# A change to a kernel

A Trainium2 kernel in Tile for eight cores. Each change is traced through the code before it is run; then its result is given, and at the end why.

## The inputs

From the reference program:

~~~python
kernel_name = 'mk_decoder_preln_d1_seqx_r4_a5c9f9'
~~~

The reference program's inputs, by name, type and shape, before any split over the cores:

~~~text
x: bfloat16 [16, 256, 256]
ctx_1024: bfloat16 [16, 256, 256]
L0_attn_w_qkv: bfloat16 [256, 768]
L0_attn_w_out: bfloat16 [256, 256]
L0_attn_b_out: bfloat16 [256]
L0_xattn_ln_media_w: bfloat16 [256]
L0_xattn_ln_media_b: bfloat16 [256]
L0_xattn_ln_lat_w: bfloat16 [256]
L0_xattn_ln_lat_b: bfloat16 [256]
L0_xattn_Wq: bfloat16 [256, 512]
L0_xattn_Wk: bfloat16 [256, 512]
L0_xattn_Wv: bfloat16 [256, 512]
L0_xattn_Wout: bfloat16 [512, 256]
L0_ffn_Wm: bfloat16 [256, 256]
L0_ffn_bm: bfloat16 [256]
L0_ffn_expert_emb: bfloat16 [32, 16]
L0_ffn_W1: bfloat16 [16, 32, 128]
L0_ffn_b1: bfloat16 [16, 128]
L0_ffn_W2: bfloat16 [16, 128, 32]
L0_ffn_b2: bfloat16 [16, 32]
L0_ffn_Wo: bfloat16 [256, 256]
L0_ffn_bo: bfloat16 [256]
~~~

## The kernel

This version passes the check below. Lines that stand in the diff are not repeated here, as marked.

~~~python
import contextlib
import numpy as np
from concourse import bass, mybir
from concourse.kernels.custom_comms.operand import DstId, remote_transfer
from concourse.libnrt import (
    TRN2_NUM_CORES_PER_NODE as NODE,
    PhysicalAddress,
    get_dma_mask_from_physical,
    logical_to_physical_core_id,
)
BF = mybir.dt.bfloat16
F32 = mybir.dt.float32
ALU = mybir.AluOpType
ACTF = mybir.ActivationFunctionType
AX = mybir.AxisListType
BIG = 1.0e9
EPS = 1e-5
RMAX = 1.0e18
RMIN = 1.0e-18
def input_shard_spec():
    sh = (("core_a", "core_b", "hbm"), None, None)
    return {"x": sh, "ctx_1024": sh}
def _const_arrays():
    cb = np.zeros((128, 256), np.float32)
    cb[:, 0:128] = np.eye(128)
    for hp in range(4):
        for e in range(16):
            a = e // 4
            cb[32 * hp + e, 128 + 32 * a:128 + 32 * a + 32] = 1.0
    bits = np.ascontiguousarray((cb.view(np.uint32) >> 16).astype(np.uint16))
    theta = 1.0 / 10000.0 ** (np.arange(0, 16, 2, dtype=np.float32) / np.float32(16))
    ang = np.outer(np.arange(256, dtype=np.float32), theta.astype(np.float32))
    cos = np.concatenate([np.cos(ang)] * 2, -1)
    sin = np.concatenate([-np.sin(ang), np.sin(ang)], -1)
    cf = np.zeros((128, 88 + 128), np.float32)
    for j in range(2):
        cf[:, 16 * j:16 * j + 16] = cos[j::2]
        cf[:, 32 + 16 * j:32 + 16 * j + 16] = sin[j::2]
    for hp in range(4):
        for e in range(16):
            for b in range(4):
                cf[32 * hp + e, 64 + b] = 1.0 if e % 4 == b else 0.0
                cf[32 * hp + e, 68 + b] = 0.0 if e % 4 == b else -BIG
    cf[:, 72:88] = -1e-6 * np.arange(16)
    cf[:, 88:216] = bits.view(np.float32)
    return cf
def kernel(tc, ins, outs):
    nc = tc.nc
    cf_d = nc.inline_tensor(_const_arrays(), name="cftab")
    with contextlib.ExitStack() as es:
        pool = lambda n, b, **k: es.enter_context(tc.tile_pool(name=n, bufs=b, **k))
        cp = pool("const", 1)
# ... lines 53 to 61 stand in the diff
            n = int(np.prod(shape[1:]))
            ap = ap[:, 0:n]
            if len(shape) == 3:
                ap = ap.rearrange("p (a b) -> p a b", a=shape[1])
            elif len(shape) == 4:
                ap = ap.rearrange("p (a b c) -> p a b c", a=shape[1], b=shape[2])
            return ap
        def bg():
            return big.tile([128, 2, 512], F32, name="bgt", tag="bgt")
        def mm(out, l, r, start=True, stop=True):
            nc.tensor.matmul(out, l, r, start=start, stop=stop)
        def wload(name, src, shape, q=None):
            t = cp.tile(shape, BF, name=name)
            (q or nc.sync).dma_start(out=t[:], in_=src)
            return t
        cf = cp.tile([128, 216], F32, name="cf")
        x_sb = [wload("x0", ins["x"][0].rearrange("(p j) d -> p j d", j=2), [128, 2, 256])]
        nc.scalar.dma_start(out=cf[:], in_=cf_d[:])
        x_sb.append(wload("x1i", ins["x"][1].rearrange("(p j) d -> p j d", j=2), [128, 2, 256]))
        wqkv = wload("wqkv", ins["L0_attn_w_qkv"].rearrange("(c p) n -> p c n", p=128), [128, 2, 768], nc.scalar)
        c_sb = [wload(f"c{b}", ins["ctx_1024"][b].rearrange("(p j) d -> p j d", j=2), [128, 2, 256]) for b in range(2)]
        ident = cf[:, 88:152].bitcast(BF)
        selA = cf[:, 152:216].bitcast(BF)
        vec = cp.tile([128, 4, 32], BF, name="vec")
        vf = vec[:].rearrange("p a d -> p (a d)")
        nc.vector.memset(vec[:], 0.0)
        wout = wload("wout", ins["L0_attn_w_out"].rearrange("(c p) n -> p c n", p=128), [128, 2, 256], nc.scalar)
        bout = wload("bout", ins["L0_attn_b_out"][:].unsqueeze(0), [1, 256], nc.scalar)
        for i, n in enumerate(["L0_xattn_ln_media_w", "L0_xattn_ln_media_b", "L0_xattn_ln_lat_w", "L0_xattn_ln_lat_b", "L0_ffn_bm"]):
            nc.sync.dma_start(out=vf[2 * i:2 * i + 2, :], in_=ins[n].rearrange("(c p) -> c p", p=128))
        wk = wload("wk", ins["L0_xattn_Wk"].rearrange("(c p) n -> p c n", p=128), [128, 2, 512])
        wv = wload("wv", ins["L0_xattn_Wv"].rearrange("(c p) n -> p c n", p=128), [128, 2, 512])
        wq = wload("wq", ins["L0_xattn_Wq"].rearrange("(c p) n -> p c n", p=128), [128, 2, 512])
        wo2 = wload("wo2", ins["L0_xattn_Wout"].rearrange("(c p) n -> p c n", p=128), [128, 4, 256])
        wm = wload("wm", ins["L0_ffn_Wm"].rearrange("(c p) n -> p c n", p=128), [128, 2, 256])
        embD = cp.tile([128, 64], BF, name="embD")
        nc.vector.memset(embD[:], 0.0)
        for a in range(4):
            nc.sync.dma_start(out=embD[32 * a:32 * a + 32, 16 * a:16 * a + 16], in_=ins["L0_ffn_expert_emb"][:, :])
        w1 = cp.tile([128, 4, 128], BF, name="w1")
        w2 = cp.tile([128, 4, 4, 32], BF, name="w2")
        w2v = ins["L0_ffn_W2"].rearrange("(a b) i o -> b i a o", b=4)
        b1r = cp.tile([128, 128], BF, name="b1r")
        nc.vector.memset(b1r[:], 0.0)
        b2bd = cp.tile([128, 128], BF, name="b2bd")
        nc.vector.memset(b2bd[:], 0.0)
        for a in range(4):
            nc.sync.dma_start(out=b1r[32 * a:32 * a + 16], in_=ins["L0_ffn_b1"][:, :])
        for a in range(4):
            nc.sync.dma_start(out=w1[32 * a:32 * a + 32], in_=ins["L0_ffn_W1"][4 * a:4 * a + 4].rearrange("b d i -> d b i"))
        for b in range(4):
            nc.sync.dma_start(out=w2[:, b], in_=w2v[b])
        wo = wload("wo", ins["L0_ffn_Wo"].rearrange("(c p) n -> p c n", p=128), [128, 2, 256])
# ... lines 115 to 122 stand in the diff
            nc.gpsimd.memset(q[:].bitcast(F32), 0.0)
            qz_.append(q)
            v = cp.tile([128, 2, 16, 17], BF, name=f"va{b}")
            nc.gpsimd.memset(v[:, :, :, 16:17], 1.0)
            va_.append(v)
            v = cp.tile([128, 4, 8, 65], BF, name=f"xv{b}")
# ... lines 129 to 135 stand in the diff
        ones_r = cp.tile([1, 128], BF, name="ones_r")
        nc.gpsimd.memset(ones_r[:], 1.0)
        vecT = cp.tile([128, 16], F32, name="vecT")
        b1m = cp.tile([128, 4, 128], BF, name="b1m")
# ... lines 140 to 155 stand in the diff
        def stats(src, j, mv):
# ... lines 157 to 163 stand in the diff
            ve = wp.tile([128, 2], F32, name="ve", tag="ve" + tag)
            nc.vector.tensor_scalar(ve[:], mv[:, :, 1], 1.0 + EPS if double else 1.0, EPS * EPS if double else EPS, op0=ALU.mult, op1=ALU.add)
            rs = wp.tile([128, 2], F32, name="rs", tag="rs" + tag)
            nc.gpsimd.tensor_tensor(rs[:], ve[:], nhalf[:, 0:2], op=ALU.pow)
# ... lines 168 to 174 stand in the diff
            return pt
# ... lines 176 to 191 stand in the diff
                t1 = wp.tile([128, 32, 16], F32, name="t1", tag="t1")
                t2 = wp.tile([128, 32, 16], F32, name="t2", tag="t2")
                p3 = pqk.rearrange("p (h d) -> p h d", d=16)
                cs = cf[:, 16 * j:16 * j + 16].unsqueeze(1)
                sn = cf[:, 32 + 16 * j:48 + 16 * j].unsqueeze(1)
                nc.vector.tensor_tensor(t1[:], p3, cs.to_broadcast([128, 32, 16]), op=ALU.mult)
                nc.vector.tensor_tensor(t2[:, :, 0:8], p3[:, :, 8:16], sn[:, :, 0:8].to_broadcast([128, 32, 8]), op=ALU.mult)
                nc.vector.tensor_tensor(t2[:, :, 8:16], p3[:, :, 0:8], sn[:, :, 8:16].to_broadcast([128, 32, 8]), op=ALU.mult)
                qo = qz[:, j].rearrange("p (y w) -> p y w", y=2)[:, :, 0:256].rearrange("p y (r t d) -> p y r t d", r=8, d=16)[:, :, :, 0, :]
                nc.vector.tensor_tensor(qo, t1[:, 0:16].rearrange("p (r y) d -> p y r d", y=2), t2[:, 0:16].rearrange("p (r y) d -> p y r d", y=2), op=ALU.add)
# ... lines 202 to 214 stand in the diff
            nc.any.tensor_copy(kT[:], pk)
            s.update(qT=qT, kT=kT)
        def new_P():
            return wp.tile([128, 8192], BF, name="P", tag="P")
        def attn_scores(b, P):
            qT, kT = S[b]["qT"], S[b]["kT"]
            for c in range(2):
                for r2 in range(2):
                    for kt in range(2):
                        t = bg()
                        for ri in range(2):
                            r = 2 * r2 + ri
# ... lines 227 to 239 stand in the diff
        def attn_scores_safe(b, P):
            qT, kT = S[b]["qT"], S[b]["kT"]
            Pv = P[:].rearrange("p (k h q) -> p k h q", k=2, h=16)
# ... lines 243 to 276 stand in the diff
            s = S[b]
# ... lines 278 to 284 stand in the diff
        def x_kv(b, half):
# ... lines 286 to 292 stand in the diff
                        mm(pk[:, mi, :], wk[:, c, 128 * m:128 * m + 128], kv[:, c, 256 * half:256 * half + 256], c == 0, c == 1)
# ... lines 294 to 327 stand in the diff
                        t = bg()
                        for ki in range(2):
                            kt = 2 * k2 + ki
# ... lines 331 to 356 stand in the diff
            s["x2"] = x2
        def bad_flag():
            rcf = RC[:].rearrange("p b j h -> p (b j h)")
            mx = wp.tile([128, 2], F32, name="fmx", tag="fmx")
            nc.vector.tensor_reduce(mx[:, 0:1], rcf, axis=AX.X, op=ALU.max)
            nc.vector.tensor_reduce(mx[:, 1:2], rcf, axis=AX.X, op=ALU.min)
            g1 = wp.tile([128, 1], F32, name="fg1", tag="fg1")
# ... lines 364 to 370 stand in the diff
            return fl
# ... lines 372 to 383 stand in the diff
                    nc.scalar.activation(hT[:, c2, :], ph, ACTF.Identity, bias=vecT[:, 8 + c2:9 + c2])
                else:
                    nc.vector.tensor_scalar(hT[:, c2, :], ph, vecT[:, 8 + c2:9 + c2], None, op0=ALU.add)
            t4 = wp.tile([128, 8, 256], BF, name="t4", tag="t4")
            t4v = t4[:].rearrange("p (c hp) t -> p hp c t", c=2)
# ... lines 389 to 395 stand in the diff
            B3 = [128, 16, 16]
            L = wp.tile(B3, F32, name="L", tag="L", bufs=1)
            nc.vector.tensor_tensor(L[:], pl, cf[:, 72:88].unsqueeze(1).to_broadcast(B3), op=ALU.add)
            m1 = wp.tile([128, 16], F32, name="m1", tag="m1")
            nc.vector.tensor_reduce(m1[:], L[:], axis=AX.X, op=ALU.max)
            m1b = m1[:].unsqueeze(2).to_broadcast(B3)
            U = wp.tile([128, 2, 2, 8, 32], BF, name="U", tag="U")
            def U_(k, w):
                return U[:, :, k, :, 16 * w:16 * w + 16]
            def v4(ap):
                return ap.rearrange("p (j h) e -> p j h e", j=2)
            Lm = wp.tile(B3, F32, name="Lm", tag="Lm", bufs=1)
            oh1 = wp.tile(B3, F32, name="oh1", tag="oh1", bufs=1)
            nc.vector.tensor_tensor(oh1[:], L[:], m1b, op=ALU.is_equal)
            nc.vector.scalar_tensor_tensor(Lm[:], oh1[:], -3.0e38, L[:], op0=ALU.mult, op1=ALU.add)
            m2 = wp.tile([128, 16], F32, name="m2", tag="m2")
            nc.vector.tensor_reduce(m2[:], Lm[:], axis=AX.X, op=ALU.max)
            oh2 = wp.tile(B3, F32, name="oh2", tag="oh2", bufs=1)
            nc.vector.tensor_tensor(oh2[:], Lm[:], m2[:].unsqueeze(2).to_broadcast(B3), op=ALU.is_equal)
            E = wp.tile(B3, F32, name="E", tag="E", bufs=1)
            nc.gpsimd.tensor_tensor(E[:], L[:], m1b, op=ALU.subtract)
# ... lines 417 to 423 stand in the diff
            rs = wp.tile([128, 16], F32, name="rsm", tag="rsm")
            nc.vector.reciprocal(rs[:], sm[:])
            nc.vector.tensor_tensor(E[:], E[:], rs[:].unsqueeze(2).to_broadcast(B3), op=ALU.mult)
            for k, oh in ((0, oh1), (1, oh2)):
                nc.gpsimd.tensor_copy(U_(k, 0), v4(oh[:]))
                nc.vector.tensor_tensor(U_(k, 1), v4(oh[:]), v4(E[:]), op=ALU.mult)
            wa = wp.tile([128, 8, 2, 2, 4], F32, name="wa", tag="wa")
# ... lines 431 to 437 stand in the diff
                        nc.tensor.transpose(pu[:, hh, k, 128 * j:128 * j + 128], U[:, j, k, 4 * hh:4 * hh + 4, :].rearrange("p h e -> p (h e)"), ident)
# ... lines 439 to 547 stand in the diff
~~~

## The check

Each version is built for the chip and then run in the instruction-level simulator with its race detector on. The run must end, and the outputs must be finite and agree with the reference within bounds. A version can fail by a data race, a semaphore race, a deadlock, NaN or inf, wrong values, a read of memory that it has not written, or a refusal by the build. The simulator fills memory that was never written with NaN and refuses most reads of bytes that still belong to an earlier tile. Tile gives a tile its slot at its first write; tiles of one tag take their slots in the order in which the code first writes them, while other ready work may be reordered; a deadlock over slots is found when the kernel is built.

## Change 1, to the kernel above

~~~diff
--- before.py
+++ after.py
@@ -53,9 +53,9 @@
         wp = pool("work", 2)
         rp = pool("res", 2)
         big = pool("big", 2, space=bass.MemoryType.PSUM)
-        mmp = pool("mm", 4, space=bass.MemoryType.PSUM)
-        def ps(shape, dt=F32):
-            t = mmp.tile([128, 512], F32, name="mmt", tag="mmt")
+        mmp = pool("mm", 2, space=bass.MemoryType.PSUM)
+        def ps(g, shape, dt=F32):
+            t = mmp.tile([128, 512], F32, name=f"mm{g}", tag=f"mm{g}")
             ap = t[:]
             if dt == BF:
                 ap = ap.bitcast(BF)
@@ -115,8 +115,9 @@
         for a in range(4):
             nc.sync.dma_start(out=b2bd[32 * a + 16:32 * a + 32, 32 * a:32 * a + 32], in_=ins["L0_ffn_b2"][:, :])
         bo = wload("bo", ins["L0_ffn_bo"][:].unsqueeze(0), [1, 256])
-        nhalf = cp.tile([128, 16], F32, name="nhalf")
-        nc.gpsimd.memset(nhalf[:], -0.5)
+        nhalf = cp.tile([128, 17], F32, name="nhalf")
+        nc.gpsimd.memset(nhalf[:, 0:16], -0.5)
+        nc.gpsimd.memset(nhalf[:, 16:17], -1.0)
         qz_, va_, xv_ = [], [], []
         for b in range(2):
             q = cp.tile([128, 2, 544], BF, name=f"qz{b}")
@@ -129,7 +130,7 @@
             nc.gpsimd.memset(v[:, :, :, 64:65], 1.0)
             xv_.append(v)
         warm = cp.tile([128, 16], F32, name="warm")
-        nc.scalar.activation(warm[:], nhalf[:], ACTF.Exp)
+        nc.scalar.activation(warm[:], nhalf[:, 0:16], ACTF.Exp)
         RC = cp.tile([128, 2, 2, 24], F32, name="RC")
         ones = cp.tile([128, 1], BF, name="ones")
         nc.gpsimd.memset(ones[:], 1.0)
@@ -140,16 +141,16 @@
         b2T = cp.tile([128, 128], BF, name="b2T")
         b2wo = cp.tile([128, 2, 256], BF, name="b2wo")
         def setup_x():
-            pv = ps([128, 128], BF)
+            pv = ps(0, [128, 128], BF)
             nc.tensor.transpose(pv, vf, ident)
             nc.vector.tensor_copy(vecT[:], pv[:, 0:16])
         def setup_ffn():
             for b in range(4):
                 nc.vector.tensor_scalar(b1m[:, b, :], b1r[:], cf[:, 64 + b:65 + b], cf[:, 68 + b:69 + b], op0=ALU.mult, op1=ALU.add)
-            pb = ps([128, 128], BF)
+            pb = ps(1, [128, 128], BF)
             nc.tensor.transpose(pb, b2bd[:], ident)
             nc.vector.tensor_copy(b2T[:], pb)
-            pw = ps([128, 2, 256])
+            pw = ps(1, [128, 2, 256])
             for c in range(2):
                 mm(pw[:, c], b2T[:], wo[:, c, :])
             nc.vector.tensor_copy(b2wo[:], pw)
@@ -157,7 +158,7 @@
             st = wp.tile([128, 6], F32, name="st", tag="st", bufs=4)
             nc.vector.bn_stats(st[:], src)
             nc.vector.bn_aggr(mv[:, j, :], st[:])
-        def layernorm(src, tag, double=False):
+        def layernorm(b, src, tag, double=False):
             mv = wp.tile([128, 2, 2], F32, name="mv", tag="mv" + tag)
             for j in range(2):
                 stats(src[:, j, :], j, mv)
@@ -168,7 +169,7 @@
             xn = wp.tile([128, 2, 256], BF, name="xn", tag="xn")
             for j in range(2):
                 nc.vector.tensor_scalar(xn[:, j, :], src[:, j, :], mv[:, j, 0:1], rs[:, j:j + 1], op0=ALU.subtract, op1=ALU.mult)
-            pt = ps([128, 2, 256], BF)
+            pt = ps(b, [128, 2, 256], BF)
             for c in range(2):
                 for j in range(2):
                     nc.tensor.transpose(pt[:, c, 128 * j:128 * j + 128], xn[:, j, 128 * c:128 * c + 128], ident)
@@ -176,16 +177,16 @@
         S = [dict() for _ in range(2)]
         def attn_qkv(b):
             s = S[b]
-            pt = layernorm(x_sb[b][:], "a")
+            pt = layernorm(b, x_sb[b][:], "a")
             xnT = wp.tile([128, 2, 256], BF, name="xnT", tag="xnT")
             nc.any.tensor_copy(xnT[:], pt)
             qz, va = qz_[b], va_[b]
             kn = wp.tile([128, 2, 256], BF, name="kn", tag="kn")
             for j in range(2):
-                pqk = ps([128, 512])
+                pqk = ps(b, [128, 512])
                 for c in range(2):
                     mm(pqk, xnT[:, c, 128 * j:128 * j + 128], wqkv[:, c, 0:512], c == 0, c == 1)
-                pvv = ps([128, 256])
+                pvv = ps(b, [128, 256])
                 for c in range(2):
                     mm(pvv, xnT[:, c, 128 * j:128 * j + 128], wqkv[:, c, 512:768], c == 0, c == 1)
                 nc.scalar.copy(va[:, j, :, 0:16], pvv.rearrange("p (h d) -> p h d", d=16))
@@ -202,13 +203,13 @@
                 nc.gpsimd.tensor_tensor(kn[:, j].rearrange("p (h d) -> p h d", d=16), t1[:, 16:32], t2[:, 16:32], op=ALU.add)
             qT = wp.tile([128, 2, 2, 256], BF, name="qT", tag="qT")
             kT = wp.tile([128, 2, 256], BF, name="kT", tag="kT")
-            pq = ps([128, 2, 2, 256], BF)
+            pq = ps(b, [128, 2, 2, 256], BF)
             for c in range(2):
                 for y in range(2):
                     for j in range(2):
                         nc.tensor.transpose(pq[:, c, y, 128 * j:128 * j + 128], qz[:, j, 256 * y + 128 * c:256 * y + 128 * c + 128], ident)
             nc.vector.tensor_copy(qT[:], pq)
-            pk = ps([128, 2, 256], BF)
+            pk = ps(b, [128, 2, 256], BF)
             for c in range(2):
                 for j in range(2):
                     nc.tensor.transpose(pk[:, c, 128 * j:128 * j + 128], kn[:, j, 128 * c:128 * c + 128], ident)
@@ -227,13 +228,13 @@
                             mm(t[:, ri, :], kT[32 * r:32 * r + 32, c, 128 * kt:128 * kt + 128], qT[32 * r:32 * r + 32, c].rearrange("p y t -> p (y t)"))
                         o = 4096 * kt + 2048 * c + 1024 * r2
                         nc.scalar.activation(P[:, o:o + 1024], t[:].rearrange("p r q -> p (r q)"), ACTF.Exp, scale=0.25)
-        def safe_block(s_ps, n, scale, dsts):
+        def safe_block(b, s_ps, n, scale, dsts):
             nm = wp.tile([128, 1], F32, name="snm", tag="snm")
             nc.vector.tensor_reduce(nm[:], s_ps, axis=AX.X, op=ALU.max, negate=True)
             nc.vector.tensor_scalar(nm[:], nm[:], scale, None, op0=ALU.mult)
             e = wp.tile([128, 512], BF, name="sex", tag="sex", bufs=1)
             nc.scalar.activation(e[:, 0:n], s_ps, ACTF.Exp, bias=nm[:], scale=scale)
-            pt = ps([128, n], BF)
+            pt = ps(b, [128, n], BF)
             for k in range(n // 128):
                 nc.tensor.transpose(pt[:, 128 * k:128 * k + 128], e[:, 128 * k:128 * k + 128], ident)
             nc.vector.tensor_copy(dsts, pt.rearrange("p (k q) -> p k q", q=128))
@@ -243,34 +244,38 @@
             for j in range(2):
                 for h in range(16):
                     c, r, y = h // 8, (h // 2) % 4, h % 2
-                    sp = ps([128, 256])
+                    sp = ps(b, [128, 256])
                     mm(sp, qT[32 * r:32 * r + 32, c, y, 128 * j:128 * j + 128], kT[32 * r:32 * r + 32, c, :])
-                    safe_block(sp, 256, 0.25, Pv[:, :, h, 128 * j:128 * j + 128])
-        def attn_core(b, safe=False):
+                    safe_block(b, sp, 256, 0.25, Pv[:, :, h, 128 * j:128 * j + 128])
+        def scores(b, safe=False):
+            S[b]["P"] = new_P()
+            (attn_scores_safe if safe else attn_scores)(b, S[b]["P"])
+        def attn_out(b):
             s = S[b]
             va = va_[b]
-            P = new_P()
-            (attn_scores_safe if safe else attn_scores)(b, P)
-            Pv = P[:].rearrange("p (k h q) -> p k h q", k=2, h=16)
+            Pv = s["P"][:].rearrange("p (k h q) -> p k h q", k=2, h=16)
             x1 = rp.tile([128, 2, 256], F32, name="x1", tag="x1")
-            for j in range(2):
-                po = ps([128, 16, 17])
-                for h in [8, 9, 10, 11] + list(range(8)) + [12, 13, 14, 15]:
-                    for kt in (1, 0):
-                        mm(po[:, h, :], Pv[:, kt, h, 128 * j:128 * j + 128], va[:, kt, h, :], kt == 1, kt == 0)
+            os_ = []
+            for j in range(2):
+                po = ps(b, [128, 16, 17])
+                for h in range(16):
+                    for kt in range(2):
+                        mm(po[:, h, :], Pv[:, kt, h, 128 * j:128 * j + 128], va[:, kt, h, :], kt == 0, kt == 1)
                 rc = RC[:, b, j, 0:16]
                 nc.vector.reciprocal(rc, po[:, :, 16])
-                o = wp.tile([128, 16, 16], BF, name="o", tag="o")
+                o = wp.tile([128, 16, 16], BF, name="o", tag="o", bufs=4)
                 nc.vector.tensor_tensor(o[:], po[:, :, 0:16], rc.unsqueeze(2).to_broadcast([128, 16, 16]), op=ALU.mult)
-                pt2 = ps([128, 2, 128], BF)
-                for c in range(2):
-                    nc.tensor.transpose(pt2[:, c, :], o[:].rearrange("p h d -> p (h d)")[:, 128 * c:128 * c + 128], ident)
+                os_.append(o)
+            for j in range(2):
+                pt2 = ps(b, [128, 2, 128], BF)
+                for c in range(2):
+                    nc.tensor.transpose(pt2[:, c, :], os_[j][:].rearrange("p h d -> p (h d)")[:, 128 * c:128 * c + 128], ident)
                 oT = wp.tile([128, 2, 128], BF, name="oT", tag="oT")
                 nc.vector.tensor_copy(oT[:], pt2)
-                py = ps([128, 256])
-                for c in range(2):
-                    mm(py, oT[:, c, :], wout[:, c, :], c == 0, False)
-                mm(py, ones_r[:], bout[:], False, True)
+                py = ps(b, [128, 256])
+                mm(py, ones_r[:], bout[:], True, False)
+                for c in range(2):
+                    mm(py, oT[:, c, :], wout[:, c, :], False, c == 1)
                 nc.vector.tensor_tensor(x1[:, j, :], py, x_sb[b][:, j, :], op=ALU.add)
             s["x1"] = x1
         def x_ctx(b):
@@ -278,7 +283,7 @@
             kv = wp.tile([128, 2, 512], BF, name="kv", tag="kv")
             xk = wp.tile([128, 4, 512], BF, name="xk", tag="xk")
             s.update(kv=kv, xk=xk, xv=xv_[b])
-            pt = layernorm(c_sb[b][:], "c")
+            pt = layernorm(b, c_sb[b][:], "c")
             for c in range(2):
                 nc.vector.tensor_scalar(kv[:, c, 0:256], pt[:, c, :], vecT[:, 0 + c:1 + c], vecT[:, 2 + c:3 + c], op0=ALU.mult, op1=ALU.add)
             x_kv(b, 0)
@@ -286,7 +291,7 @@
             s = S[b]
             kv, xk, xv = s["kv"], s["xk"], s["xv"]
             for m2 in range(2):
-                pk = ps([128, 2, 256])
+                pk = ps(b, [128, 2, 256])
                 for mi in range(2):
                     m = 2 * m2 + mi
                     for c in range(2):
@@ -294,34 +299,38 @@
                 nc.any.tensor_copy(xk[:, 2 * m2:2 * m2 + 2, 256 * half:256 * half + 256], pk)
             for k2 in range(2):
                 kt = 2 * half + k2
-                pvv = ps([128, 512])
+                pvv = ps(b, [128, 512])
                 for c in range(2):
                     mm(pvv, kv[:, c, 128 * kt:128 * kt + 128], wv[:, c, :], c == 0, c == 1)
                 nc.any.tensor_copy(xv[:, kt, :, 0:64], pvv.rearrange("p (h d) -> p h d", d=64))
-        def x_core(b, safe=False):
-            s = S[b]
-            kv, xk, xv, x1 = s["kv"], s["xk"], s["xv"], s["x1"]
-            pt = layernorm(x1[:], "z", double=True)
+        def x_proj(b):
+            s = S[b]
+            kv, x1 = s["kv"], s["x1"]
+            pt = layernorm(b, x1[:], "z", double=True)
             for c in range(2):
                 nc.vector.tensor_scalar(kv[:, c, 256:512], pt[:, c, :], vecT[:, 4 + c:5 + c], vecT[:, 6 + c:7 + c], op0=ALU.mult, op1=ALU.add)
             xq = wp.tile([128, 4, 256], BF, name="xq", tag="xq")
             for m2 in range(2):
-                pk = ps([128, 2, 256])
+                pk = ps(b, [128, 2, 256])
                 for mi in range(2):
                     m = 2 * m2 + mi
                     for c in range(2):
                         mm(pk[:, mi, :], wq[:, c, 128 * m:128 * m + 128], kv[:, c, 256:512], c == 0, c == 1)
                 nc.any.tensor_copy(xq[:, 2 * m2:2 * m2 + 2, :], pk)
             x_kv(b, 1)
-            P = new_P()
-            Pv = P[:].rearrange("p (h k q) -> p h k q", h=8, k=4)
+            s["xq"] = xq
+        def x_scores(b, safe=False):
+            s = S[b]
+            xk, xq = s["xk"], s["xq"]
+            s["P"] = new_P()
+            Pv = s["P"][:].rearrange("p (h k q) -> p h k q", h=8, k=4)
             if safe:
                 for j in range(2):
                     for h in range(8):
                         rows = slice(64 * (h % 2), 64 * (h % 2) + 64)
-                        sp = ps([128, 512])
+                        sp = ps(b, [128, 512])
                         mm(sp, xq[rows, h // 2, 128 * j:128 * j + 128], xk[rows, h // 2, :])
-                        safe_block(sp, 512, 0.125, Pv[:, h, :, 128 * j:128 * j + 128])
+                        safe_block(b, sp, 512, 0.125, Pv[:, h, :, 128 * j:128 * j + 128])
             else:
                 for c in range(4):
                     for k2 in range(2):
@@ -331,26 +340,30 @@
                             for r in range(2):
                                 mm(t[:, r, 256 * ki:256 * ki + 256], xk[64 * r:64 * r + 64, c, 128 * kt:128 * kt + 128], xq[64 * r:64 * r + 64, c, :])
                         nc.scalar.activation(Pv[:, 2 * c:2 * c + 2, 2 * k2:2 * k2 + 2, :].rearrange("p r k q -> p r (k q)"), t[:], ACTF.Exp, scale=0.125)
+        def x_out(b):
+            s = S[b]
+            xv, x1 = s["xv"], s["x1"]
+            Pv = s["P"][:].rearrange("p (h k q) -> p h k q", h=8, k=4)
             x2 = rp.tile([128, 2, 256], F32, name="x2", tag="x2")
             o2 = [wp.tile([128, 8, 64], BF, name="xo", tag="xo", bufs=4) for _ in range(2)]
             for hh in range(2):
                 for j in range(2):
-                    po = ps([128, 4, 65])
-                    for h4 in (2, 0, 1, 3):
+                    po = ps(b, [128, 4, 65])
+                    for h4 in range(4):
                         h = 4 * hh + h4
-                        for kt in (3, 0, 1, 2):
-                            mm(po[:, h4, :], Pv[:, h, kt, 128 * j:128 * j + 128], xv[:, kt, h, :], kt == 3, kt == 2)
+                        for kt in range(4):
+                            mm(po[:, h4, :], Pv[:, h, kt, 128 * j:128 * j + 128], xv[:, kt, h, :], kt == 0, kt == 3)
                     rc = RC[:, b, j, 16 + 4 * hh:20 + 4 * hh]
                     nc.vector.reciprocal(rc, po[:, :, 64])
                     nc.vector.tensor_tensor(o2[j][:, 4 * hh:4 * hh + 4, :], po[:, :, 0:64], rc.unsqueeze(2).to_broadcast([128, 4, 64]), op=ALU.mult)
             for j in range(2):
                 o = o2[j]
-                pt2 = ps([128, 4, 128], BF)
+                pt2 = ps(b, [128, 4, 128], BF)
                 for c in range(4):
                     nc.tensor.transpose(pt2[:, c, :], o[:].rearrange("p h d -> p (h d)")[:, 128 * c:128 * c + 128], ident)
                 oT = wp.tile([128, 4, 128], BF, name="xoT", tag="xoT")
                 nc.any.tensor_copy(oT[:], pt2)
-                py = ps([128, 256])
+                py = ps(b, [128, 256])
                 for c in range(4):
                     mm(py, oT[:, c, :], wo2[:, c, :], c == 0, c == 3)
                 nc.vector.tensor_tensor(x2[:, j, :], py, x1[:, j, :], op=ALU.add)
@@ -364,7 +377,7 @@
             nc.vector.tensor_scalar(g1[:], mx[:, 0:1], RMAX, None, op0=ALU.is_le)
             g2 = wp.tile([128, 1], BF, name="fg2", tag="fg2")
             nc.vector.scalar_tensor_tensor(g2[:], mx[:, 1:2], RMIN, g1[:], op0=ALU.is_ge, op1=ALU.mult)
-            pf = ps([128, 1])
+            pf = ps(1, [128, 1])
             mm(pf[0:1, :], g2[:], ones[:])
             fl = wp.tile([1, 1], mybir.dt.int32, name="ffl", tag="ffl")
             nc.vector.tensor_scalar(fl[:], pf[0:1, :], 127.5, None, op0=ALU.is_lt)
@@ -372,12 +385,12 @@
         def ffn_route(b):
             s = S[b]
             x2 = s["x2"]
-            pt = layernorm(x2[:], "f")
+            pt = layernorm(b, x2[:], "f")
             fT = wp.tile([128, 2, 256], BF, name="fT", tag="fT")
             nc.any.tensor_copy(fT[:], pt)
             hT = wp.tile([128, 2, 256], BF, name="hT", tag="hT")
             for c2 in range(2):
-                ph = ps([128, 256])
+                ph = ps(b, [128, 256])
                 for c in range(2):
                     mm(ph, wm[:, c, 128 * c2:128 * c2 + 128], fT[:, c, :], c == 0, c == 1)
                 if c2 == 0:
@@ -389,7 +402,7 @@
             for hp in range(4):
                 for a in range(4):
                     nc.sync.dma_start(out=t4v[32 * a:32 * a + 32, hp], in_=hT[32 * hp:32 * hp + 32])
-            pl = ps([128, 16, 16])
+            pl = ps(b, [128, 16, 16])
             for j in range(2):
                 for c in range(2):
                     mm(pl[:, 8 * j + 4 * c:8 * j + 4 * c + 4, :].rearrange("p h e -> p (h e)"), hT[:, c, 128 * j:128 * j + 128], embD[:])
@@ -417,7 +430,7 @@
             nc.scalar.activation(E[:], E[:], ACTF.Tanh, scale=0.5)
             Ed = wp.tile(B3, F32, name="Ed", tag="Ed", bufs=1)
             nc.vector.tensor_scalar(Ed[:], E[:], -1.0, 1.0, op0=ALU.mult, op1=ALU.add)
-            nc.vector.reciprocal(Ed[:], Ed[:])
+            nc.gpsimd.tensor_tensor(Ed[:], Ed[:], nhalf[:, 16:17].unsqueeze(1).to_broadcast(B3), op=ALU.pow)
             nc.vector.scalar_tensor_tensor(E[:], E[:], 1.0, Ed[:], op0=ALU.add, op1=ALU.mult)
             sm = wp.tile([128, 16], F32, name="sm", tag="sm")
             nc.vector.tensor_reduce(sm[:], E[:], axis=AX.X, op=ALU.add)
@@ -431,7 +444,7 @@
             for k in range(2):
                 for j in range(2):
                     nc.vector.tensor_reduce(wa[:, :, j, k, :], U[:, j, k, :, 16:32].rearrange("p h (a b) -> p h a b", b=4), axis=AX.X, op=ALU.add)
-            pu = ps([128, 2, 2, 256], BF)
+            pu = ps(b, [128, 2, 2, 256], BF)
             for hh in range(2):
                 for k in range(2):
                     for j in range(2):
@@ -439,109 +452,137 @@
             ohT = wp.tile([128, 2, 2, 256], BF, name="ohT", tag="ohT")
             nc.any.tensor_copy(ohT[:], pu)
             s.update(t4=t4, wa=wa, ohT=ohT)
+        def ffn_rows(h):
+            return slice(32 * (h % 4), 32 * (h % 4) + 32)
+        def ffn_oh(b, h):
+            return S[b]["ohT"][ffn_rows(h), h // 4].rearrange("p k t -> p (k t)")
+        def ffn_mask(b, p):
+            X = wp.tile([128, 2, 2, 256], BF, name="X", tag="X")
+            t = bg()
+            for hi in range(2):
+                h = 2 * p + hi
+                mm(t[:, hi, :], selA[ffn_rows(h), :], ffn_oh(b, h))
+            nc.vector.tensor_tensor(X[:], t[:].rearrange("p h (k t) -> p h k t", k=2), S[b]["t4"][:, 2 * p:2 * p + 2, :].unsqueeze(2).to_broadcast([128, 2, 2, 256]), op=ALU.mult)
+            return X
+        def ffn_mid(b, p, X, hm, bb):
+            t = bg()
+            for hi in range(2):
+                mm(t[:, hi, :], w1[:, bb, :], X[:, hi].rearrange("p k t -> p (k t)"), True, False)
+            for hi in range(2):
+                mm(t[:, hi, :], b1m[ffn_rows(2 * p + hi), bb, :], ffn_oh(b, 2 * p + hi), False, True)
+            nc.scalar.activation(hm[:, bb], t[:], ACTF.Gelu)
+        def ffn_out(b, p, hm):
+            wa, cmb = S[b]["wa"], S[b]["cmb"]
+            Ym = wp.tile([128, 2, 2, 2, 128], BF, name="Ym", tag="Ym")
+            for hi in range(2):
+                py = ps(b, [128, 2, 2, 128])
+                for j in range(2):
+                    for k in range(2):
+                        for bb in range(4):
+                            o_ = 256 * k + 128 * j
+                            mm(py[:, j, k, :], hm[:, bb, hi, o_:o_ + 128], w2[:, bb].rearrange("p a o -> p (a o)"), bb == 0, bb == 3)
+                nc.vector.tensor_tensor(Ym[:, hi].rearrange("p j k (a o) -> p (j k a) o", o=32), py.rearrange("p j k (a o) -> p (j k a) o", o=32), wa[:, 2 * p + hi].rearrange("p j k a -> p (j k a)").unsqueeze(2).to_broadcast([128, 16, 32]), op=ALU.mult)
+            y1 = wp.tile([128, 2, 2, 128], BF, name="y1", tag="y1")
+            nc.vector.tensor_tensor(y1[:], Ym[:, :, :, 0], Ym[:, :, :, 1], op=ALU.add)
+            y2 = wp.tile([128, 2, 2, 64], BF, name="y2", tag="y2")
+            nc.vector.tensor_tensor(y2[:], y1[:, :, :, 0:64], y1[:, :, :, 64:128], op=ALU.add)
+            nc.vector.tensor_tensor(cmb[:, :, 2 * p:2 * p + 2, :].rearrange("p j h o -> p h j o"), y2[:, :, :, 0:32], y2[:, :, :, 32:64], op=ALU.add)
         def ffn(b):
-            s = S[b]
-            t4, wa, ohT, x2 = s["t4"], s["wa"], s["ohT"], s["x2"]
-            cmb = wp.tile([128, 2, 8, 32], BF, name="cmb", tag="cmb")
-            for hp2 in range(4):
-                X = wp.tile([128, 2, 2, 256], BF, name="X", tag="X")
-                rows, oh_r = [], []
-                for hi in range(2):
-                    h = 2 * hp2 + hi
-                    rows.append(slice(32 * (h % 4), 32 * (h % 4) + 32))
-                    oh_r.append(ohT[rows[hi], h // 4].rearrange("p k t -> p (k t)"))
-                pmk = [ps([128, 512]) for _ in range(2)]
-                for hi in range(2):
-                    mm(pmk[hi], selA[rows[hi], :], oh_r[hi])
-                for hi in range(2):
-                    nc.vector.tensor_tensor(X[:, hi], pmk[hi].rearrange("p (k t) -> p k t", k=2), t4[:, 2 * hp2 + hi, :].unsqueeze(1).to_broadcast([128, 2, 256]), op=ALU.mult)
+            S[b]["cmb"] = wp.tile([128, 2, 8, 32], BF, name="cmb", tag="cmb")
+            X = ffn_mask(b, 0)
+            late = None
+            for p in range(4):
                 hm = wp.tile([128, 4, 2, 512], BF, name="hm", tag="hm")
-                for bb in range(4):
-                    t = bg()
-                    for hi in range(2):
-                        mm(t[:, hi, :], w1[:, bb, :], X[:, hi].rearrange("p k t -> p (k t)"), True, False)
-                    for hi in range(2):
-                        mm(t[:, hi, :], b1m[rows[hi], bb, :], oh_r[hi], False, True)
-                    nc.scalar.activation(hm[:, bb], t[:], ACTF.Gelu)
-                Ym = wp.tile([128, 2, 2, 2, 128], BF, name="Ym", tag="Ym")
-                for hi in range(2):
-                    py = ps([128, 2, 2, 128])
-                    for j in range(2):
-                        for k in range(2):
-                            for bb in (3, 0, 1, 2):
-                                o_ = 256 * k + 128 * j
-                                mm(py[:, j, k, :], hm[:, bb, hi, o_:o_ + 128], w2[:, bb].rearrange("p a o -> p (a o)"), bb == 3, bb == 2)
-                    nc.vector.tensor_tensor(Ym[:, hi].rearrange("p j k (a o) -> p (j k a) o", o=32), py.rearrange("p j k (a o) -> p (j k a) o", o=32), wa[:, 2 * hp2 + hi].rearrange("p j k a -> p (j k a)").unsqueeze(2).to_broadcast([128, 16, 32]), op=ALU.mult)
-                y1 = wp.tile([128, 2, 2, 128], BF, name="y1", tag="y1")
-                nc.vector.tensor_tensor(y1[:], Ym[:, :, :, 0], Ym[:, :, :, 1], op=ALU.add)
-                y2 = wp.tile([128, 2, 2, 64], BF, name="y2", tag="y2")
-                nc.vector.tensor_tensor(y2[:], y1[:, :, :, 0:64], y1[:, :, :, 64:128], op=ALU.add)
-                nc.vector.tensor_tensor(cmb[:, :, 2 * hp2:2 * hp2 + 2, :].rearrange("p j h o -> p h j o"), y2[:, :, :, 0:32], y2[:, :, :, 32:64], op=ALU.add)
-            ot = s["ot"]
-            for j in range(2):
-                pc = ps([128, 2, 128], BF)
+                ffn_mid(b, p, X, hm, 0)
+                ffn_mid(b, p, X, hm, 1)
+                Xn = ffn_mask(b, p + 1) if p < 3 else None
+                if late:
+                    ffn_out(*late)
+                ffn_mid(b, p, X, hm, 2)
+                ffn_mid(b, p, X, hm, 3)
+                late, X = (b, p, hm), Xn
+            ffn_out(*late)
+        def ffn_tail(b):
+            s = S[b]
+            cmb, ohT, x2, ot = s["cmb"], s["ohT"], s["x2"], s["ot"]
+            cTs = []
+            for j in range(2):
+                pc = ps(b, [128, 2, 128], BF)
                 for c in range(2):
                     nc.tensor.transpose(pc[:, c, :], cmb[:, j].rearrange("p h o -> p (h o)")[:, 128 * c:128 * c + 128], ident)
-                cT = wp.tile([128, 2, 128], BF, name="cT", tag="cT")
+                cT = wp.tile([128, 2, 128], BF, name="cT", tag="cT", bufs=4)
                 nc.any.tensor_copy(cT[:], pc)
-                pf = ps([128, 256])
-                for c in range(2):
-                    mm(pf, cT[:, c, :], wo[:, c, :], c == 0, False)
+                cTs.append(cT)
+            for j in range(2):
+                pf = ps(b, [128, 256])
+                mm(pf, ones_r[:], bo[:], True, False)
                 for k in range(2):
                     for c in range(2):
                         mm(pf, ohT[:, c, k, 128 * j:128 * j + 128], b2wo[:, c, :], False, False)
-                mm(pf, ones_r[:], bo[:], False, True)
+                for c in range(2):
+                    mm(pf, cTs[j][:, c, :], wo[:, c, :], False, c == 1)
                 nc.vector.tensor_tensor(ot[:, j, :], pf, x2[:, j, :], op=ALU.add)
-        every = cp.tile([128, 2, 7, 512], BF, name="every")
-        nc.gpsimd.memset(every[:].rearrange("p b r d -> p (b r d)").bitcast(F32), 0.0)
-        def gather():
-            with tc.collective(replica_groups=[list(range(8))], shared_outs=[every[:]], sems=2) as cc:
+        every = cp.tile([128, 2, 7, 2, 256], BF, name="every")
+        nc.gpsimd.memset(every[:].rearrange("p b r j d -> p (b r j d)").bitcast(F32), 0.0)
+        def gather(b):
+            ot = S[b]["ot"]
+            with tc.collective(replica_groups=[list(range(8))], shared_outs=[every[:, b]], sems=2) as cc:
                 for arm in tc.SwitchCoreId([mybir.EngineType.Pool], n=2 * NODE):
                     phys = [logical_to_physical_core_id(arm.logical % NODE - arm.logical % 8 + r, arm.node_id_4 & 1, trn_type="TRN2") for r in range(8)]
                     rank = arm.logical % 8
                     assert phys[rank] == arm.pa.phys
+                    masks = [get_dma_mask_from_physical(p, phys[0]) for p in phys]
                     if rank:
                         pa = PhysicalAddress.from_phys(phys[0])
-                        for b in range(2):
+                        for j in range(2):
                             cc.remote_dma_fused([remote_transfer(
                                 dst_ids=[DstId(rid=pa.rid, pnc=pa.pnc)],
-                                dma_engine_mask=get_dma_mask_from_physical(phys[rank], phys[0]),
-                                remote_sem=cc.sems[b].sem,
-                                src=S[b]["ot"][:].rearrange("p j d -> p (j d)"),
-                                dst=every[:, b, rank - 1, :],
+                                dma_engine_mask=masks[rank],
+                                remote_sem=cc.sems[j].sem,
+                                src=ot[:, j],
+                                dst=every[:, b, rank - 1, j],
                             )])
                     else:
-                        cc.wait_entry_barrier(synchronizes=[every[:]])
-                        n = sum(bin(get_dma_mask_from_physical(phys[r], phys[0])).count("1") for r in range(1, 8))
-                        for b in range(2):
-                            cc.wait_inc(cc.sems[b], n, acquire=[every[:, b]])
-            ov = outs[0].rearrange("(r b) (p j) d -> b p r (j d)", b=2, j=2)
-            for b in range(2):
-                nc.scalar.dma_start(out=ov[b, :, 0, :], in_=S[b]["ot"][:].rearrange("p j d -> p (j d)"))
-            for b in range(2):
-                nc.sync.dma_start(out=ov[b, :, 1:8, :], in_=every[:, b])
+                        cc.wait_entry_barrier(synchronizes=[every[:, b]])
+                        n = sum(bin(m).count("1") for m in masks[1:])
+                        for j in range(2):
+                            cc.wait_inc(cc.sems[j], n, acquire=[every[:, b, :, j]])
+            ov = outs[0].rearrange("(r b) (p j) d -> b j p r d", b=2, j=2)
+            for j in range(2):
+                nc.sync.dma_start(out=ov[b, j, :, 0, :], in_=ot[:, j])
+            for j in range(2):
+                nc.sync.dma_start(out=ov[b, j, :, 1:8, :], in_=every[:, b, :, j])
         for b in range(2):
             S[b]["ot"] = cp.tile([128, 2, 256], BF, name=f"ot{b}")
         attn_qkv(0)
+        scores(0)
         attn_qkv(1)
+        scores(1)
         setup_x()
+        x_ctx(0)
+        x_ctx(1)
         for b in range(2):
-            attn_core(b)
-        for b in range(2):
-            x_ctx(b)
-        for b in range(2):
-            x_core(b)
+            attn_out(b)
+            x_proj(b)
+            x_scores(b)
         setup_ffn()
         for b in range(2):
+            x_out(b)
             ffn_route(b)
         fl = bad_flag()
-        for b in range(2):
-            ffn(b)
+        ffn(0)
         bad = nc.values_load(fl[:], min_val=0, max_val=1, skip_runtime_bounds_check_because="the flag is a comparison's result")
         with tc.If(bad != 0, preferred_fallthrough_block=False):
             for b in range(2):
-                attn_core(b, safe=True)
-                x_core(b, safe=True)
+                scores(b, safe=True)
+                attn_out(b)
+                x_proj(b)
+                x_scores(b, safe=True)
+                x_out(b)
                 ffn_route(b)
-                ffn(b)
-        gather()
+            ffn(0)
+        ffn_tail(0)
+        gather(0)
+        ffn(1)
+        ffn_tail(1)
+        gather(1)
~~~

### Trace

1. Hunks in order.
   - Pool `mm` goes from 4 slots of one tag to tags `mm0` and `mm1`, 2 slots each.
   - `nhalf` grows to 17 columns, with -1.0 in the last.
   - `ps` gains a batch argument everywhere.
   - `attn_core` splits into `scores` and `attn_out`; `x_core` splits into `x_proj`, `x_scores` and `x_out`. P and xq travel through `S[b]`.
   - Matmul accumulation orders change.
   - The reciprocal of `Ed` becomes a GpSimd pow.
   - `ffn` becomes `ffn_mask`/`ffn_mid`/`ffn_out` with one pair delayed, plus `ffn_tail`. `cmb` moves into `S[b]["cmb"]`.
   - `every` is reshaped and `gather` runs once per batch.
   - The driver puts `ffn(0)` before and inside the `If`, and `ffn_tail(0)`, `ffn(1)` and `ffn_tail(1)` after it.

2. PSUM space. `bgt` is [128, 2, 512] F32, 4096 bytes or 2 banks, times 2 slots: 4 banks. `mm0` and `mm1` are one bank each, times 2 slots: 4 banks. The total is 8, and the Trainium skill's PSUM page gives 8 banks per partition. Everything fits exactly.

3. Do the `ps` rings lock up? In `attn_out`, po(j=0) and po(j=1) take both slots of `mm{b}`; each is drained by the reciprocal and the multiply into `o` (`bufs=4`) before pt2 needs a slot. In `ffn_out`, py for hi=0 and hi=1 are each drained by one multiply. `setup_ffn` takes pb then pw on `mm1`, and pb is drained to `b2T` first. No tile here waits on a later tile of its own tag.

4. Accumulation groups. In `py[:, j, k, :]` four groups share one bank, each starting at bb==0 and ending at bb==3 before the next starts. A later start clears bits but not data, so finished groups keep their values. `ffn_mid` opens hi=0 and hi=1 together, but `t[:, hi, :]` is 2048 bytes, a bank each. In `attn_out`, `py` starts with the bias row and stops at c==1; in `ffn_tail`, `pf` starts with `bo` and stops at c==1. Each chain has exactly one start, its first matmul.

5. `nhalf` and the pow. Column 16 is written by `nc.gpsimd.memset(nhalf[:, 16:17], -1.0)`. `E` is L minus its row maximum, so at most 0; tanh lies in [-1, 0] and Ed in [1, 2], so power -1 is finite. Both operands are SBUF tiles, legal for GpSimd. The warm activation reads 16 columns into a 16-column tile.

6. The `ffn` pipeline. For p=0, X0 is masked, hm0 parts 0 and 1 are made, X1 is masked, then parts 2 and 3. For p=1, hm1 takes the second slot, X2 takes X0's slot after its last `ffn_mid`, and `ffn_out` reads hm0. For p=2, hm2 takes hm0's slot, whose readers were issued at p=1. For p=3, `Xn` is None, and `ffn_out(*late)` ends with hm3. Each wait is on earlier work only.

7. P slots. `scores(0)` and `scores(1)` fill both. `x_scores(0)` needs P0's slot, released after `attn_out(0)`, which is coded earlier. `x_scores(1)` likewise follows `attn_out(1)`. Inside the `If`, new P tiles follow both `x_out` calls.

8. The gather. Per batch, each sender targets `every[:, b, rank - 1, j]`, [128, 256], from `ot[:, j]` of the same shape. The root waits on `cc.sems[j]` for n summed over seven masks, acquiring `every[:, b, :, j]`. `every` stays 2·7·512·2 = 14336 bytes. The output view `b j p r d` gives [128, 7, 256] against the same source shape. The two collectives have separate `sems=2` and disjoint halves; nothing printed makes them share a count.

9. Which tiles are read after the `If`? Previously the `If` body ended in `ffn(b)`, and after it only `S[b]["ot"]`, a constant-pool tile, was read. Now `ffn_tail(0)` runs after it with `cmb, ohT, x2, ot = s["cmb"], s["ohT"], s["x2"], s["ot"]`. Tracing the body executes its Python whether or not the chip takes the branch: `ffn(0)` inside runs `S[b]["cmb"] = wp.tile(...)` again, `x_out` rebinds `x2`, and `ffn_route` rebinds `t4`, `wa` and `ohT` for both batches. So every later read names the tile made inside the branch.

10. Is the branch taken? The flag is `pf < 127.5`, where pf sums 128 per-partition good bits. Ordinary reciprocals lie between 1e-18 and 1e18, so pf = 128, the flag is 0, and `bad != 0` is false. The body, with all writes of those tiles, is skipped.

11. Could slot reuse give the same bytes by luck? `x2`, `t4`, `wa` and `ohT` are each made for b=0 and b=1 before the branch and again inside it. If the two slots went in rotation, the third would land on the first and the fourth on the second, so old bytes would have the right numbers, though owned by the earlier tile. `cmb` differs: only `ffn(0)` made one before the branch, so its tile takes one slot. The tile inside is the second of its tag, and the other slot of the two is free and untouched.

12. Following `cmb`: `ffn_out` before the branch writes the first tile, and nothing ever reads that one. `ffn_out` inside the branch would write the second, but is skipped. Then `nc.tensor.transpose(pc[:, c, :], cmb[:, j]...)` in `ffn_tail(0)` reads the second tile. In rotation those bytes have no writer on the taken path. Were the allocator to hand back the first slot instead, the bytes would be those of an earlier tile, with usable values. Which slot the free pool yields is not printed.

13. Remaining post-branch reads: `ffn(1)` reads `S[1]["ohT"]`, `S[1]["t4"]` and `S[1]["wa"]`, all rebound in the skipped body. They have the same ownership problem but come later in the code than the first `cmb` transpose. `b2wo` and `bo` are constants written before the branch.

14. Weighing: the space, rings, accumulation and gather close. The fault is the tiles named after the `If` whose only writers sit in a skipped branch. The first met is `cmb` in `ffn_tail(0)`, in a slot never written or still belonging to another tile. The NaN fill could surface it as a NaN instead, but the underlying event is the unwritten read. A pass would need every slot to coincide and the ownership check to stay quiet. The forecast is a refused or unwritten read.

Verdict before the run: it reads memory that it has not written, or goes out of bounds (chance of passing: 23 in 100).

### Result

The version read memory that it had not written, or went out of bounds.

~~~text
concourse.bass_interp.WorkerFailure: Worker process crashed during simulation: 1 (exit code 1), 2 (exit code 1), 3 (exit code 1), 4 (exit code 1), 5 (exit code 1), 6 (exit code 1), 7 (exit code 1), 8 (exit code 1)
Worker 1 raised RuntimeError: Attempt to read data for sbuf tensor ohT_3430 (id: 469) accessed memory that's potentially conflicting with
- ohT_1098 (line 452, id: 143)
(The other workers' errors are in this exception's `raised`, and on stderr.)
~~~

## Trying a fix

Steps 9, 11 and 13 found this fault: ohT_3430 is the skipped branch's tile, while ohT_1098 (line 452, id 143) still owns the bytes. The repair gives x2, t4, wa, ohT and cmb one tile per batch, as ot has, so both paths share names.

~~~diff
--- before.py
+++ after.py
@@ -345,5 +345,5 @@
             xv, x1 = s["xv"], s["x1"]
             Pv = s["P"][:].rearrange("p (h k q) -> p h k q", h=8, k=4)
-            x2 = rp.tile([128, 2, 256], F32, name="x2", tag="x2")
+            x2 = s["x2"]
             o2 = [wp.tile([128, 8, 64], BF, name="xo", tag="xo", bufs=4) for _ in range(2)]
             for hh in range(2):
@@ -398,5 +398,5 @@
                 else:
                     nc.vector.tensor_scalar(hT[:, c2, :], ph, vecT[:, 8 + c2:9 + c2], None, op0=ALU.add)
-            t4 = wp.tile([128, 8, 256], BF, name="t4", tag="t4")
+            t4 = s["t4"]
             t4v = t4[:].rearrange("p (c hp) t -> p hp c t", c=2)
             for hp in range(4):
@@ -441,5 +441,5 @@
                 nc.gpsimd.tensor_copy(U_(k, 0), v4(oh[:]))
                 nc.vector.tensor_tensor(U_(k, 1), v4(oh[:]), v4(E[:]), op=ALU.mult)
-            wa = wp.tile([128, 8, 2, 2, 4], F32, name="wa", tag="wa")
+            wa = s["wa"]
             for k in range(2):
                 for j in range(2):
@@ -450,5 +450,5 @@
                     for j in range(2):
                         nc.tensor.transpose(pu[:, hh, k, 128 * j:128 * j + 128], U[:, j, k, 4 * hh:4 * hh + 4, :].rearrange("p h e -> p (h e)"), ident)
-            ohT = wp.tile([128, 2, 2, 256], BF, name="ohT", tag="ohT")
+            ohT = s["ohT"]
             nc.any.tensor_copy(ohT[:], pu)
             s.update(t4=t4, wa=wa, ohT=ohT)
@@ -489,5 +489,4 @@
             nc.vector.tensor_tensor(cmb[:, :, 2 * p:2 * p + 2, :].rearrange("p j h o -> p h j o"), y2[:, :, :, 0:32], y2[:, :, :, 32:64], op=ALU.add)
         def ffn(b):
-            S[b]["cmb"] = wp.tile([128, 2, 8, 32], BF, name="cmb", tag="cmb")
             X = ffn_mask(b, 0)
             late = None
@@ -555,4 +554,9 @@
         for b in range(2):
             S[b]["ot"] = cp.tile([128, 2, 256], BF, name=f"ot{b}")
+            S[b]["x2"] = cp.tile([128, 2, 256], F32, name=f"x2{b}")
+            S[b]["t4"] = cp.tile([128, 8, 256], BF, name=f"t4{b}")
+            S[b]["wa"] = cp.tile([128, 8, 2, 2, 4], F32, name=f"wa{b}")
+            S[b]["ohT"] = cp.tile([128, 2, 2, 256], BF, name=f"ohT{b}")
+            S[b]["cmb"] = cp.tile([128, 2, 8, 32], BF, name=f"cmb{b}")
         attn_qkv(0)
         scores(0)
~~~

Every tile read after the If is now written before it, or by code after it, and a taken branch overwrites the same bytes. Each tag had two slots and now has two constant tiles, so SBUF use stays equal. The remaining risk is what the first fault hid: two collectives in turn, and fresh work tiles after the If. Neither shows a fault in the printed code, so passing is likely. Chance of passing: 80 in 100.

The patched version failed with a semaphore race.

~~~text
concourse.bass_interp.WorkerRaceCondition: Worker process crashed during simulation: 8 (exit code 1)
Worker 8 raised bass_rust.SemaphoreRace: Pool (I-3747) waits for semaphore $255 monotonic_255 >= 16, which can be met by core 7 (I-3742) (incremented it to 2), core 2 (I-3742) (incremented it to 4), core 4 (I-3742) (incremented it to 6), core 5 (I-3742) (incremented it to 8), core 6 (I-3742) (incremented it to 10), core 3 (I-3742) (incremented it to 12), core 1 (I-3742) (incremented it to 14), core 0 (I-3742) (incremented it to 16) and also by core 2 (I-3742) (incremented it to 4), core 4 (I-3742) (incremented it to 6), core 5 (I-3742) (incremented it to 8), core 6 (I-3742) (incremented it to  [cut]
~~~

### A second try, on top of the first

The first fault is gone; it hid another from the change's two `gather` calls. On worker 8, core 7, Pool waits for $255 >= 16: eight cores, 2 each, all by I-3742, likely the entry barrier's ready signals. The alternative list lacks core 7's 2, so another increment must fill it; the cut hides it, likely a ready signal of the second collective. Root's `wait_inc` holds no engine, and its `every[:, 1]` is untouched; nothing orders such a signal of another sender after core 7's wait or the eight counted increments. A repair can order it or leave one barrier. Blocking in root's `wait_inc` would order root's signal only after the seven sends, not the peers' signals after core 7's wait. One collective after both tails removes the second barrier; each batch gets one semaphore, counting two halves.

~~~diff
--- before.py
+++ after.py
@@ -524,7 +524,6 @@
         every = cp.tile([128, 2, 7, 2, 256], BF, name="every")
         nc.gpsimd.memset(every[:].rearrange("p b r j d -> p (b r j d)").bitcast(F32), 0.0)
-        def gather(b):
-            ot = S[b]["ot"]
-            with tc.collective(replica_groups=[list(range(8))], shared_outs=[every[:, b]], sems=2) as cc:
+        def gather():
+            with tc.collective(replica_groups=[list(range(8))], shared_outs=[every[:]], sems=2) as cc:
                 for arm in tc.SwitchCoreId([mybir.EngineType.Pool], n=2 * NODE):
                     phys = [logical_to_physical_core_id(arm.logical % NODE - arm.logical % 8 + r, arm.node_id_4 & 1, trn_type="TRN2") for r in range(8)]
@@ -534,22 +533,25 @@
                     if rank:
                         pa = PhysicalAddress.from_phys(phys[0])
-                        for j in range(2):
-                            cc.remote_dma_fused([remote_transfer(
-                                dst_ids=[DstId(rid=pa.rid, pnc=pa.pnc)],
-                                dma_engine_mask=masks[rank],
-                                remote_sem=cc.sems[j].sem,
-                                src=ot[:, j],
-                                dst=every[:, b, rank - 1, j],
-                            )])
+                        for b in range(2):
+                            for j in range(2):
+                                cc.remote_dma_fused([remote_transfer(
+                                    dst_ids=[DstId(rid=pa.rid, pnc=pa.pnc)],
+                                    dma_engine_mask=masks[rank],
+                                    remote_sem=cc.sems[b].sem,
+                                    src=S[b]["ot"][:, j],
+                                    dst=every[:, b, rank - 1, j],
+                                )])
                     else:
-                        cc.wait_entry_barrier(synchronizes=[every[:, b]])
+                        cc.wait_entry_barrier(synchronizes=[every[:]])
                         n = sum(bin(m).count("1") for m in masks[1:])
-                        for j in range(2):
-                            cc.wait_inc(cc.sems[j], n, acquire=[every[:, b, :, j]])
+                        for b in range(2):
+                            cc.wait_inc(cc.sems[b], 2 * n, acquire=[every[:, b]])
             ov = outs[0].rearrange("(r b) (p j) d -> b j p r d", b=2, j=2)
-            for j in range(2):
-                nc.sync.dma_start(out=ov[b, j, :, 0, :], in_=ot[:, j])
-            for j in range(2):
-                nc.sync.dma_start(out=ov[b, j, :, 1:8, :], in_=every[:, b, :, j])
+            for b in range(2):
+                for j in range(2):
+                    nc.sync.dma_start(out=ov[b, j, :, 0, :], in_=S[b]["ot"][:, j])
+            for b in range(2):
+                for j in range(2):
+                    nc.sync.dma_start(out=ov[b, j, :, 1:8, :], in_=every[:, b, :, j])
         for b in range(2):
             S[b]["ot"] = cp.tile([128, 2, 256], BF, name=f"ot{b}")
@@ -587,6 +589,5 @@
             ffn(0)
         ffn_tail(0)
-        gather(0)
         ffn(1)
         ffn_tail(1)
-        gather(1)
+        gather()
~~~

One collective leaves no second round of ready signals to fill core 7's count. The new risk is the total: each of seven senders makes two transfers per batch on that batch's semaphore, so the root counts 2 * n and acquires the whole half. Shapes and bytes stay as they were, and the constant tiles stay. The numerics have not been compared yet, but the printed code shows no fault there. Chance of passing: 85 in 100.

The patched version passed the check.

The last run passed; the patched version was not run on a chip. The constant tiles and the single collective cure both faults, but no run tested the collective hunks apart. The patch orders more than needed: batch 0's sends follow `ffn(1)` and `ffn_tail(1)`, and each wait covers both halves, so the early `gather(0)` is given up. "`every[:, 1]` is untouched" is false: the memset writes it. The first forecast's "Neither shows a fault" is false for the two collectives. "The alternative list lacks core 7's 2" holds only for the part of the list before the cut, so that a ready signal of the second collective fills the count is inferred.

## Why change 1 failed

Tracing an `If` body runs its Python, so a tile call there rebinds the name even where the chip skips the body. A tile read after the join must be written on both paths. Before the change `ffn(b)` ended inside the body, and of the tiles that the body writes only `S[b]["ot"]`, a `cp` tile, was read afterwards.

The second fault has its own rule. For a wait for at least a count, another core's increment that it did not count is safe only when ordered after the wait or after the increments that it counted. The old kernel had one collective and so one round of ready signals; the second `gather` likely added the round that raced.

On a chip the stale `ohT` bytes may hold the right values, but a read of the second `cmb` may find a slot nobody wrote. Which slot it gets is not printed, so the harm is unclear (not run).

The trace in hindsight. The forecast was right. Steps 9 and 10 decided it: the rebinding inside the body, and the flag 0 that skips it; step 11 adds the slot reuse the message shows. Step 14's "The first met is `cmb` in `ffn_tail(0)`" is right for the order of the code but false as a forecast of the refused read, which was of `ohT`. Step 9 is too wide in "every later read names the tile made inside the branch": `ffn(1)` makes its own `cmb` after the `If`, and `ffn_tail(1)` reads that one. Step 9 also overlooks `every`, another `cp` tile, which the old `gather` read after the `If`. Step 13's list of remaining reads leaves out `ohT` and `x2` in `ffn_tail(0)` and `ffn_tail(1)`. Recounted: `every` 14336 bytes, PSUM 8 banks, good bits 128 against 127.5; all hold. Step 12 left the slot of the second `cmb` open, and no run settles it. Its doubt between unwritten and foreign bytes is settled for `ohT` as foreign.

Step 8 looked at the data semaphores and the halves of `every`, and left out the ready signals. The second run showed a race on a semaphore that likely counts them, so step 14's "gather close" does not hold; the patched version has one collective.

To carry over. When a consumer is moved behind a runtime `If` whose body re-runs its producers, check that each tile it reads is also written when the body is skipped, and that its name was not last bound by a tile call inside the body. When one collective becomes two whose ready signals count on the same semaphore, check also that the second one's ready signals are ordered after the first one's barrier waits or the increments that those count.
